# A change to a kernel

A Trainium2 kernel in raw Bass. Each change is traced through the code before it is run; then its result is given, and at the end why.

## The inputs

From the reference program:

~~~python
kernel_name = 'mk_gnn_preln_d2_gnn_r32_069f83'
~~~

The reference program's inputs, by name, type and shape:

~~~text
x: float32 [3125, 256]
src: int32 [50000]
dst: int32 [50000]
edge_type_16: int32 [50000]
edge_weight1: float32 [50000, 1]
L0_gnn_W_pool: float32 [256, 256]
L0_gnn_b_pool: float32 [256]
L0_gnn_W_self: float32 [256, 256]
L0_gnn_b_self: float32 [256]
L0_gnn_W_neigh: float32 [256, 256]
L0_gnn_b_neigh: float32 [256]
L1_gnn_task_embedding: float32 [256]
L1_gnn_edge_emb: float32 [16, 256]
L1_gnn_msg_W: float32 [256, 256]
L1_gnn_msg_b: float32 [256]
L1_gnn_att_W1: float32 [1024, 256]
L1_gnn_att_b1: float32 [256]
L1_gnn_att_W2: float32 [256, 1]
L1_gnn_att_b2: float32 [1]
L1_gnn_edge_scale: float32 []
L1_gnn_ma_W1: float32 [256, 512]
L1_gnn_ma_b1: float32 [512]
L1_gnn_ma_W2: float32 [512, 512]
L1_gnn_ma_b2: float32 [512]
L1_gnn_up_W1: float32 [512, 256]
L1_gnn_up_b1: float32 [256]
L1_gnn_up_W2: float32 [256, 256]
L1_gnn_up_b2: float32 [256]
L1_gnn_ua_W1: float32 [256, 512]
L1_gnn_ua_b1: float32 [512]
L1_gnn_ua_W2: float32 [512, 512]
L1_gnn_ua_b2: float32 [512]
L1_gnn_ln_g: float32 [256]
L1_gnn_ln_b: float32 [256]
~~~

## The kernel

This version passes the check below. Parts that the changes do not touch are left out, as marked.

~~~python
import concourse.bass as bass
from concourse import mybir
from contextlib import ExitStack
from itertools import count
def gnn_two_layers(nc, A, out):
    fp32, bf16, i32 = mybir.dt.float32, mybir.dt.bfloat16, mybir.dt.int32
    ALU, ACT, AX = mybir.AluOpType, mybir.ActivationFunctionType, mybir.AxisListType
    P = 128
    N, D = A["x"].shape
    E = A["src"].shape[0]
    TY = A["L1_gnn_edge_emb"].shape[0]
    WIN = P - TY
    NT = -(-N // WIN)
    LAST = N - (NT - 1) * WIN
    GN = 4
    NG = NT // GN
# ... lines 17 to 23 left out
    SG = 4
# ... lines 25 to 61 left out
    with top:
        def sbt(name, shape, dt, ctx=top):
            return ctx.enter_context(nc.sbuf_tensor(name, shape, dt))
        ps = top.enter_context(nc.psum_tensor("ps", [P, 8 * 512], fp32))
# ... lines 66 to 86 left out
        def bank(b, n=1):
            return ps[:, b * 512:(b + n) * 512]
# ... lines 89 to 108 left out
        with b1:
# ... lines 110 to 113 left out
            def sem(name):
                first_sems.append(nc.alloc_semaphore(name))
                return first_sems[-1]
# ... lines 117 to 174 left out
            def _(eng):
# ... lines 176 to 190 left out
                for i in range(NG):
                    for n, (k0, k1) in enumerate(halves_of(i)):
                        eng.wait_ge(hpo_ready, i + n + 1)
                        rows = slice((i * GN + k0) * WIN, (i * GN + k1) * WIN)
# ... lines 195 to 200 left out
            def _(eng):
# ... lines 202 to 207 left out
                eng.activation(wpT[:, :], bank(7), ACT.Copy).then_inc(wT_ready, 1)
# ... lines 209 to 212 left out
                for i in range(NG + 2):
# ... lines 214 to 221 left out
                    if 1 <= i <= NG:
# ... lines 223 to 226 left out
                        eng.activation(hT[(i - 1) % 2][:, :].rearrange("p (k c) -> p k c", k=GN), src, ACT.Copy).then_inc(hT_ready, 1)
# ... lines 228 to 278 left out
            def _(eng):
# ... lines 280 to 305 left out
                def scales(i):
                    g = slice(i * GN, (i + 1) * GN)
# ... lines 308 to 330 left out
        def has(g):
            return 0 <= g < NGR
        def wait(eng, sem, n):
            if n > 0:
                eng.wait_ge(sem, n)
# ... lines 336 to 339 left out
        def windows(eng, g):
            n = next(load_no)
            regs = [eng.alloc_register(name=f"win{n}_{k}") for k in range(SG)]
# ... lines 343 to 362 left out
        with b2:
# ... lines 364 to 607 left out
            def _(eng):
# ... lines 609 to 620 left out
                for n, w in enumerate((wsT, wn)):
                    eng.wait_ge(wT_ps, n + 1)
                    eng.activation(w[:, :], bank(n), ACT.Copy).then_inc(wT_ready, 1)
                eng.wait_ge(wT_ready, 2)
                for j in range(CH):
# ... lines 626 to 630 left out
                    eng.activation(weighted_at(j), row_at(j), ACT.Copy, scale=chain_w[:, j:j + 1]).then_inc(gw_ready, 1)
                    i = at(j, X_PUT, XS, NG)
                    if i is not None:
# ... lines 634 to 637 left out
                        eng.activation(hT[i % 2][:, :].rearrange("p (k c) -> p k c", k=GN), src, ACT.Copy).then_inc(hT_ready, 1)
# ... lines 639 to 645 left out
                eng.activation(carry, bank(5)[:, 0:D], ACT.Copy).then_inc(carried, 1)
# ... lines 647 to 786 left out
            def _(eng):
# ... lines 788 to 828 left out
                def split_nodes(part):
                    if part == 0:
                        after(eng.tensor_scalar(quo[:, :], own[:, :], 1.0 / WIN, 0.5 / WIN - 0.5, ALU.mult, ALU.add))
                        after(eng.tensor_copy(part_i[:, :], quo[:, :]))
                    if part == 1:
# ... lines 834 to 836 left out
                    if part == 2:
                        after(eng.tensor_scalar(off[:, :], low[:, :], 0.0, None, ALU.is_lt))
                        after(eng.tensor_tensor(quo[:, :], quo[:, :], off[:, :], ALU.subtract))
                    if part == 3:
                        after(eng.tensor_scalar(off[:, :], low[:, :], float(WIN), None, ALU.is_ge))
                        after(eng.tensor_tensor(quo[:, :], quo[:, :], off[:, :], ALU.add))
                    if part == 4:
# ... lines 844 to 858 left out
                def slots(part):
                    if part == 0:
# ... lines 861 to 864 left out
                    if part == 1:
                        after(eng.tensor_tensor(nsl[:, :], s_f[:, 1:NT + 1], s_f[:, 0:NT], ALU.subtract))
# ... lines 867 to 870 left out
                    if part == 2:
# ... lines 872 to 878 left out
                    if part == 3:
# ... lines 880 to 885 left out
                        after(eng.tensor_tensor(cp[:, :], jf[:, :], cp[:, :], ALU.subtract))
# ... lines 887 to 889 left out
                def batch(q):
# ... lines 891 to 895 left out
                    jj = slice(q * BJ, q * BJ + n)
# ... lines 897 to 900 left out
                def weights(part):
                    if part == 0:
# ... lines 903 to 908 left out
                    if part == 1:
# ... lines 910 to 921 left out
                    if part == 2:
# ... lines 923 to 927 left out
                        after(eng.tensor_tensor(rres, rsb, rpart[:, 0:D], ALU.subtract))
                    if part == 3:
                        after(eng.tensor_copy(rpart[:, D:2 * D], rres))
                        after(eng.tensor_tensor(rres2, rres, rpart[:, D:2 * D], ALU.subtract))
                        after(eng.tensor_copy(rpart[:, 2 * D:3 * D], rres2))
                    if part == 4:
# ... lines 934 to 936 left out
                    if part == 5:
                        eng.wait_ge(tps, 5)
                        eng.tensor_copy(em[:, :], bank(5)[0:TY, 0:D]).then_inc(em_taken, 1)
                def tie():
                    first = slice(0, 1)
# ... lines 942 to 950 left out
                def ends(part):
                    if part == 0:
                        eng.wait_ge(hot_used, NBJ)
                        eng.tensor_copy(cnt_n[:, :], bank(2)[0:WIN, 0:NT]).then_inc(cnt_taken, 1)
                    if part == 1:
# ... lines 956 to 961 left out
                        after(eng.tensor_tensor(end_f[:, :], end_f[:, :], end_t[:, :], ALU.subtract))
                        after(eng.tensor_tensor(end_f[:, :], bank(0)[0:WIN, 0:NT], end_f[:, :], ALU.add))
                    if part == 2:
# ... lines 965 to 969 left out
                        late = slice(GN, NT)
                        after(eng.scalar_tensor_tensor(out=end_t[:, late], in0=bank(0)[0:WIN, 2 * NT + GN:3 * NT], scalar=float(P * CH),
                                                       in1=end_f[:, late], op0=ALU.add, op1=ALU.subtract))
# ... lines 973 to 1017 left out
                    o = hf * (P + 1)
                    eng.tensor_tensor_scan(run[:, o + 1:o + P + 1], link[:, :], bank(4)[:, hf * P:(hf + 1) * P], -NEG,
                                           ALU.add, ALU.max).then_inc(ran, 1)
                eng.wait_ge(tied_ready, GN)
            for old in first_sems:
                nc.release_semaphore(old)
        chains.close()
        qw = sbt("qw", [P, NT * 3 * D], bf16)
        qw3 = qw[:, :].rearrange("p (w c) -> p w c", w=NT)
        lng = sbt("lng", [WIN, D], fp32)
        power = sbt("power", [WIN, 8], fp32)
        b34 = ExitStack()
        with b34:
            def s(name, shape, dt):
                return sbt(name, shape, dt, b34)
            def sem(name):
                return b34.enter_context(nc.semaphore(name))
            RING = 6
            LAG = 3
            KG = 2
            gbuf = s("gbuf", [P, (RING - 1) * SG * SW], fp32)
            gath = [gbuf[:, r * SG * SW:(r + 1) * SG * SW] for r in range(RING - 1)] + [attw[:, :]]
            pm = [gbuf[:, r * GN * 2 * D:(r + 1) * GN * 2 * D] for r in range(2)]
            h, hb, ngb = ([gbuf[0:WIN, (4 + 2 * n + r) * GN * D:(5 + 2 * n + r) * GN * D] for r in range(2)] for n in range(3))
            placed = s("placed", [P, 3 * SG * WIN], fp32)
            place = [placed[:, r * SG * WIN:(r + 1) * SG * WIN] for r in range(3)]
            qr = placed[0:WIN, 0:GN * D]
            qr3 = qr.rearrange("p (k d) -> p k d", k=GN)
            key = [wn[:, :].bitcast(bf16), s("key", [P, KG * GW], bf16)[:, :]]
            hot = [halves[:, 0:GW], halves[:, GW:2 * GW]]
            logit = [s(f"logit{r}", [P, SG], fp32) for r in range(3)]
            onec = cols[:, 0:1]
            ramp = bank(7)[:, AW:AW + P]
            pnum = bank(7)[:, AW + P:AW + P + 1]
            upb2, lnb, st, mv, ve, rs, nb = (acc[0:WIN, a:b] for a, b in zip(SMALL[:-2], SMALL[1:-1]))
            st3 = st.rearrange("p (t c) -> p t c", t=NT)
            mv3 = mv.rearrange("p (t c) -> p t c", t=NT)
            chosen = sem("chosen")
            mended = sem("mended")
            mend_out = sem("mend_out")
            merged = sem("merged")
            n_turned = sem("n_turned")
            n_put = sem("n_put")
            types_in = sem("types_in")
            consts_in = sem("consts_in")
            n_ready = sem("n_ready")
            x1_ready = sem("x1_ready")
            bn = sem("bn_b")
            power_set = sem("power_set")
            var_ready = sem("var_ready_b")
            rs_ready = sem("rs_ready_b")
            nb_ready = sem("nb_ready_b")
            h_ready = sem("h_ready_b")
            hb_ready = sem("hb_ready")
            hb_out = [sem(f"hb_out{r}") for r in range(2)]
            t_ready = sem("t_ready_b")
            hT_ready = sem("hT_ready_b")
            pm_ready = sem("pm_ready")
# ... lines 1076 to 1086 stand in the diff
            one_set = sem("one_set")
            ramp_set = sem("ramp_set")
            got = [sem(f"got1_{r}") for r in range(RING)]
            key_in = [sem(f"key_in{r}") for r in range(2)]
            hot_ready = sem("hot_ready")
            z_ready = sem("z_ready")
            p_added = sem("p_added")
            gelu_ready = sem("gelu_ready")
            logit_ready = sem("logit_ready")
            delta_ready = sem("delta_ready")
            ew_ready = sem("ew_ready")
            match_ready = sem("match_ready")
            place_ready = sem("place_ready")
            sums_ready = sem("sums_ready")
            summed = sem("summed1")
            u_ready = sem("u_ready4")
            u_out = sem("u_out4")
            em_in = sem("em_in")
            acc3 = acc[:, 0:NT * AW].rearrange("p (w c) -> p w c", c=AW)
            block = b34.enter_context(nc.Block())
            U0, US = 6, 7
            assert U0 + US * (NT // 2 - 1) + 1 < NGR
            def pair_of(g):
                return (g - U0) // US if g >= U0 and (g - U0) % US == 0 and (g - U0) // US < NT // 2 else None
            def nodes(n0, n1, half):
                return up[:, half * NT * WIN + n0:half * NT * WIN + n1]
            def pair_cols(p, half):
                return nodes(p * 2 * WIN, (p + 1) * 2 * WIN, half).rearrange("p (k n) -> p k n", k=2)
            NM = NT * WIN
            def tiles_of(i):
                first, last = i * GN * WIN // P, (i + 1) * GN * WIN // P
                return range(first, last if i < NG - 1 else -(-NM // P))
            def nodes_in(m):
                return min(P, NM - m * P)
            def by_act(i):
                return sum((len(tiles_of(n)) + 1) // 2 for n in range(i))
            def by_vec(i):
                return sum(len(tiles_of(n)) // 2 for n in range(i))
            def slots_in(g):
                return min(SG, USED - g * SG)
            def p_by_vector(g, k):
                return slots_in(g) == SG and k == SG - 1
            def gath3(r):
                return gath[r].rearrange("p (k c) -> p k c", k=SG)
            def node_rows_of(i):
                return first_rows(i) if i < 2 else ngb[i % 2]
            QE = 1
            qf = qw[:, QE * GN * (3 * D):].bitcast(fp32)
            o_row = GW * FLD
            nat = qf[0:NGR, 0:o_row]
# ... lines 1137 to 1142 stand in the diff
                return t.rearrange("p (k d) -> p k d", k=GN)
            def pm_parts(i):
                return [(0, len(tiles_of(i)))] if i < NG - 1 else [(0, 2), (2, 3), (3, 4)]
            assert len(tiles_of(NG - 1)) == GN and max(len(tiles_of(i)) for i in range(NG)) <= GN
            def put_all(eng):
                for r in range(2):
                    eng.wait_ge(hb_out[r], 16 * len(range(r, NG, 2)))
                    eng.wait_ge(pm_out[r], 16 * sum(len(pm_parts(i)) for i in range(r, NG, 2)))
            @block.sync
            def _(eng):
                eng.wait_ge(mended, 1)
                eng.dma_start(hist_d[P * CH + 1:P * CH + 1 + P, :], mend).then_inc(mend_out, 16)
                eng.wait_ge(ngot[1], 16 * GN)
                eng.dma_start(upb2, prow(A["L1_gnn_up_b2"], WIN)).then_inc(consts_in, 16)
                eng.dma_start(lnb, prow(A["L1_gnn_ln_b"], WIN)).then_inc(consts_in, 16)
                eng.dma_start(lng[:, :], prow(A["L1_gnn_ln_g"], WIN)).then_inc(consts_in, 16)
                for i in range(NG):
                    rows = slice(i * GN * WIN, (i + 1) * GN * WIN)
                    eng.wait_ge(hb_ready, i + 1)
                    eng.dma_start(hb_d[rows, :].rearrange("(k p) d -> p k d", p=WIN), rows_by_k(hb[i % 2])).then_inc(hb_out[i % 2], 16)
                    for k0, k1 in pm_parts(i):
                        eng.wait_ge(pm_a, by_act(i) + (k1 + 1) // 2)
                        eng.wait_ge(pm_v, by_vec(i) + k1 // 2)
                        m0, m1 = tiles_of(i)[k0], tiles_of(i)[k1 - 1] + 1
                        n = nodes_in(m1 - 1)
                        eng.dma_start(pm_d[m0 * P:(m1 - 1) * P + n, :].rearrange("(k p) d -> p k d", p=n),
                                      rows_by_k(pm[i % 2])[0:n, k0:k1, :]).then_inc(pm_out[i % 2], 16)
                    if i == REC_AT:
                        eng.wait_ge(nat_in, 16 * SG)
                        eng.dma_start(qw3[WIN:P, :, :], bc(rpart, NT)).then_inc(types_in, 16)
                    if i == FLD_AT:
                        eng.wait_ge(rows_ready, 2)
                        for d, t in ((node_row_d, row_n), (type_row_d, row_t)):
                            for g0, g1 in ((0, EVEN), (EVEN, NGR)):
                                eng.dma_start(d.rearrange("(g e) -> g e", g=NGR)[g0:g1, :], t[g0:g1, :]).then_inc(rows_out, 16)
                eng.wait_ge(rows_out, 64)
                eng.wait_ge(n_ready, NG)
                eng.dma_start(acc3[WIN:P, :, 0:D], bc(em[:, :], NT)).then_inc(em_in, 16)
                for n, g in enumerate(range(0, NGR, KG)):
                    if n >= 2:
                        eng.wait_ge(hot_ready, g - KG)
                    cols_n = (min(g + KG, NGR) - g) * GW
                    key_r = key[n % 2][:, 0:cols_n]
                    eng.dma_start(key_r[0:WIN, :], prow(node_row_d[g * GW:g * GW + cols_n], WIN)).then_inc(key_in[n % 2], 16)
                    eng.dma_start(key_r[WIN:P, :], prow(type_row_d[g * GW:g * GW + cols_n], TY)).then_inc(key_in[n % 2], 16)
                eng.wait_ge(types_in, 16)
                eng.wait_ge(em_in, 16)
                eng.wait_ge(consts_in, 48)
                put_all(eng)
            @block.gpsimd
            def _(eng):
                def root(i):
                    g = slice(i * GN, (i + 1) * GN)
                    eng.wait_ge(var_ready, i + 1)
                    eng.tensor_tensor(rs[:, g], ve[:, g], power[:, 0:GN], ALU.pow).then_inc(rs_ready, 1)
                eng.memset(power[:, :], -0.5).then_inc(power_set, 1)
                eng.wait_ge(power_set, 1)
                eng.wait_ge(fld_out, 16)
                eng.wait_ge(want_ready, 1)
                eng.wait_ge(want_in, 16)
                for k in range(SG):
                    eng.indirect_dma_start(nat[:, k * P * FLD:(k + 1) * P * FLD], None, slots_d,
                                           bass.IndirectOffsetOnAxis(ap=want[0:NGR, k:k + 1], axis=0)).then_inc(nat_in, 16)
                eng.wait_ge(mend_out, 16)
                node_rows(eng, 1, first_rows(1))
                for i in range(NG):
                    if i + 2 < NG:
                        if i >= 2:
                            eng.wait_ge(n_turned, i + 1)
                        node_rows(eng, i + 2, ngb[i % 2])
                    root(i)
                eng.wait_ge(n_ready, NG)
                eng.wait_ge(hb_ready, NG)
                eng.wait_ge(x_biased, NG)
                eng.memset(acc[0:WIN, :], 0.0).then_inc(acc_zero, 1)
                eng.wait_ge(n_turned, NG)
                eng.wait_ge(t_ready, NG)
                put_all(eng)
# ... lines 1221 to 1227 stand in the diff
                        eng.indirect_dma_start(gath3(g % RING)[:, k, 0:2 * D], None, pm_d[:, :],
                                               bass.IndirectOffsetOnAxis(ap=srcs[:, g * SG + k:g * SG + k + 1], axis=0))\
                           .then_inc(got[g % RING], 16)
            @block.tensor
            def _(eng):
                def choose():
                    for k in range(GN):
                        t = k
                        ins = eng.matmul(bank(0, 2)[0:WIN, k * D:(k + 1) * D], tied[:, t * WIN:(t + 1) * WIN], carry, start=True, stop=True)
                    ins.then_inc(chosen, 1)
                def turn_n(i):
                    if i == 0:
                        eng.wait_ge(merged, 1)
                    else:
# ... lines 1242 to 1248 stand in the diff
                                                node_rows_of(i)[:, k * D + hf * P:k * D + hf * P + P], ident[0:WIN, 0:WIN])
                    ins.then_inc(n_turned, 1)
                def neigh(i):
                    eng.wait_ge(n_put, i + 1)
                    if i >= 1:
                        eng.wait_ge(x1_ready, i)
                    for k in range(GN):
                        for hf in range(2):
                            at = (i * GN + k) * ACW0 + hf * WIN
                            ins = eng.matmul(bank(0, 2)[0:WIN, k * D:(k + 1) * D], acc[:, at:at + WIN],
                                             wn[:, hf * D:(hf + 1) * D], start=hf == 0, stop=hf == 1)
                    ins.then_inc(n_ready, 1)
                def turn_h(i):
                    eng.wait_ge(h_ready, i + 1)
                    if i >= 1:
                        eng.wait_ge(pm_a, by_act(i - 1) + 1)
                        eng.wait_ge(pm_v, by_vec(i - 1) + 1)
                    for k in range(GN):
                        for hf in range(2):
                            ins = eng.transpose(bank(4, 2)[:, k * 256 + hf * WIN:k * 256 + (hf + 1) * WIN],
                                                h[i % 2][:, k * D + hf * P:k * D + hf * P + P], ident[0:WIN, 0:WIN])
                    ins.then_inc(t_ready, 1)
                def messages(i):
                    eng.wait_ge(hT_ready, i + 1)
                    for k, m in enumerate(tiles_of(i)):
                        if i >= 1 and k == 2:
                            eng.wait_ge(pm_a, by_act(i))
                        if i >= 1 and k == 3:
                            eng.wait_ge(pm_v, by_vec(i))
                        n = nodes_in(m)
                        for half, w in enumerate((attw[:, 0:2 * D], mc[:, :])):
                            for hf in range(2):
                                ins = eng.matmul(bank(4 + k)[0:n, half * D:(half + 1) * D], nodes(m * P, m * P + n, hf),
                                                 w[:, hf * D:(hf + 1) * D], start=hf == 0, stop=hf == 1)
# ... lines 1283 to 1298 stand in the diff
                    eng.wait_ge(flds_ready, 1)
                    for f, b in enumerate((2, 3, 0)):
                        for k in range(SG):
                            ins = eng.transpose(bank(b)[:, k * NGR:(k + 1) * NGR],
                                                nat3[:, k * P:(k + 1) * P, f], ident[0:NGR, 0:NGR])
                        ins.then_inc(cols_ready, 1)
                def keep_warm(n, b=6):
                    for _ in range(n):
                        eng.matmul(bank(b)[:, 0:P], ident[:, :], ident[:, :], start=True, stop=True)
                choose()
                keep_warm(12)
                turn_n(0)
                neigh(0)
                keep_warm(10)
                turn_n(1)
                neigh(1)
                for i in range(NG):
                    if i == COL_AT:
                        turn_fields()
                    turn_h(i)
                    if i + 2 < NG:
                        turn_n(i + 2)
                    messages(i)
                    if i + 2 < NG:
                        neigh(i + 2)
                    if 1 <= i <= QE:
                        keys_q(i - 1)
# ... lines 1326 to 1332 stand in the diff
                    if has(g):
                        w = windows(eng, g)
                        wait(eng, logit_ready, g - 1)
                        if pair_of(g - 1) is not None:
                            eng.wait_ge(u_out, pair_of(g - 1) + 1)
                        eng.wait_ge(hot_ready, g + 1)
                        eng.wait_ge(got[r], n * (16 * SG) + 16 * slots_in(g))
                        for k in range(slots_in(g)):
                            to = bank(2 * (g % 2), 2)[:, k * D:(k + 1) * D]
                            for part in range(3):
                                ins = eng.matmul(to, hot[g % 2][:, k * P:(k + 1) * P],
                                           qw[:, bass.ds(w[k] * (3 * D) + part * D, D)], start=part == 0,
                                           stop=part == 2 and p_by_vector(g, k))
                            if not p_by_vector(g, k):
                                ins = eng.matmul(to, ident[:, :], gath3(r)[:, k, 0:D], start=False, stop=True)
                            if k == slots_in(g) - 1:
                                ins.then_inc(z_ready, 2 - k // 2)
                            elif k % 2 == 1:
                                ins.then_inc(z_ready, 1)
                    p = pair_of(g)
                    if p is not None:
                        eng.wait_ge(logit_ready, g)
                        for f in range(2):
                            to = bank(2 * ((g + 1) % 2))[:, f * ACW0:(f + 1) * ACW0]
                            for hf in range(2):
                                ins = eng.matmul(to, upw1[:, hf * D + f * P:hf * D + (f + 1) * P],
                                                 pair_cols(p, hf), start=hf == 0, stop=hf == 1)
                        ins.then_inc(u_ready, 1)
                    if has(g - 2):
                        q = (g - 2) % RING
                        eng.wait_ge(place_ready, g - 1)
                        for k in range(slots_in(g - 2)):
                            wait(eng, summed, (g - 3) * SG + k + 1)
                            if k == SG - 1:
                                eng.wait_ge(match_ready, min(g + 1, NGR))
                                eng.wait_ge(hot_ready, min(g + 2, NGR))
                            eng.matmul(bank(4 + k)[0:WIN, 0:AW], place[q % 3][:, k * WIN:(k + 1) * WIN],
                                       gath3(q)[:, k, D:SW], start=True, stop=True).then_inc(sums_ready, 1)
                over_groups(edge_step, RING, 2)
                eng.wait_ge(logit_ready, NGR - 1)
                keep_warm(8, 2 * ((NGR - 2) % 2))
            @block.scalar
            def _(eng):
                def put_n(i):
                    eng.wait_ge(n_turned, i + 1)
                    eng.activation(acc[:, i * GN * ACW0:(i + 1) * GN * ACW0].rearrange("p (k c) -> p k c", k=GN),
                                   bank(2, 2).rearrange("p (k c) -> p k c", k=GN)[:, :, 0:ACW0], ACT.Copy).then_inc(n_put, 1)
                def rows_h(i):
                    if i >= 2:
                        eng.wait_ge(t_ready, i - 1)
                        eng.wait_ge(hb_ready, i - 1)
                    eng.wait_ge(nb_ready, i + 1)
                    for k in range(GN):
                        t = i * GN + k
                        ins = eng.activation(h[i % 2][:, k * D:(k + 1) * D], x[:, t * D:(t + 1) * D], ACT.Relu,
                                             scale=rs[:, t:t + 1], bias=nb[:, t:t + 1])
                    ins.then_inc(h_ready, 1)
                def take(i, k):
                    if k == 0 and i >= 2:
                        eng.wait_ge(pm_out[i % 2], 16 * (i // 2))
                    m = tiles_of(i)[k]
# ... lines 1394 to 1405 stand in the diff
                for i in range(NG):
# ... lines 1407 to 1426 stand in the diff
                        for half in range(2):
                            eng.wait_ge(z_ready, g * 2 + half + 1)
                            if half == 1 and slots_in(g) == SG:
                                eng.wait_ge(p_added, g + 1)
                            zb = bank(2 * (g % 2) + half)
                            eng.activation(zb, zb, ACT.Gelu).then_inc(gelu_ready, 1)
                    p = pair_of(g)
                    if p is not None:
                        eng.wait_ge(u_ready, p + 1)
                        for f in range(2):
                            from_f = bank(2 * ((g + 1) % 2))[:, f * ACW0:(f + 1) * ACW0]
                            ins = eng.activation(pair_cols(p, f), from_f.rearrange("p (k n) -> p k n", k=2),
                                                 ACT.Identity, bias=c2[:, f:f + 1])
                        ins.then_inc(u_out, 1)
                    if has(g - 1):
                        q = (g - 1) % 3
                        eng.wait_ge(logit_ready, g)
                        eng.activation(logit[q][:, :], logit[q][:, :], ACT.Tanh, bias=b2c[:, :]).then_inc(delta_ready, 1)
                        eng.wait_ge(delta_ready, g)
                        eng.activation(logit[q][:, :], logit[q][:, :], ACT.Identity, scale=esc[:, :], bias=onec).then_inc(ew_ready, 1)
                        eng.wait_ge(ew_ready, g)
                        eng.wait_ge(match_ready, g)
                        for k in range(slots_in(g - 1)):
                            at = place[q][:, k * WIN:(k + 1) * WIN]
                            ins = eng.activation(at, at, ACT.Copy, scale=logit[q][:, k:k + 1])
                        ins.then_inc(place_ready, 1)
                over_groups(edge_step, RING, 1)
            @block.vector
            def _(eng):
                eng.memset(onec, 1.0).then_inc(one_set, 1)
                def merge():
                    eng.wait_ge(ngot[0], 16 * GN)
                    eng.wait_ge(chosen, 1)
                    for k in range(GN):
                        nk = node_rows_of(0)[:, k * D:(k + 1) * D]
                        ins = eng.scalar_tensor_tensor(out=nk, in0=bank(0, 2)[0:WIN, k * D:(k + 1) * D],
                                                       scalar=keep[:, k:k + 1], in1=nk, op0=ALU.add, op1=ALU.max)
                    ins.then_inc(merged, 1)
                def mend_rows():
                    eng.wait_ge(mend_in, 16)
                    eng.tensor_tensor(mend, mend, carry, ALU.max).then_inc(mended, 1)
                def rows_x(i):
                    eng.wait_ge(n_ready, i + 1)
                    xg = x[:, i * GN * D:(i + 1) * GN * D]
                    eng.tensor_tensor(xg, bank(0, 2)[0:WIN, :], xg, ALU.add).then_inc(x1_ready, 1)
                    eng.wait_ge(x1_ready, i + 1)
                    for t in range(i * GN, (i + 1) * GN):
                        ins = eng.bn_stats(st3[:, t, :], x[:, t * D:(t + 1) * D])
                    ins.then_inc(bn, 1)
                    eng.wait_ge(bn, 2 * i + 1)
                    for t in range(i * GN, (i + 1) * GN):
                        ins = eng.bn_aggr(mv3[:, t, :], st3[:, t, :])
                    ins.then_inc(bn, 1)
                    eng.wait_ge(bn, 2 * i + 2)
                    g = slice(i * GN, (i + 1) * GN)
                    eng.tensor_scalar(ve[:, g], mv3[:, g, 1], 1e-5, None, ALU.add).then_inc(var_ready, 1)
                def shifts(i):
                    g = slice(i * GN, (i + 1) * GN)
                    eng.wait_ge(rs_ready, i + 1)
                    eng.scalar_tensor_tensor(out=nb[:, g], in0=mv3[:, g, 0], scalar=-1.0, in1=rs[:, g],
                                             op0=ALU.mult, op1=ALU.mult).then_inc(nb_ready, 1)
                def take(i, k):
                    if k == 1 and i >= 2:
                        eng.wait_ge(pm_out[i % 2], 16 * (i // 2))
                    if k >= len(tiles_of(i)):
                        return
                    m = tiles_of(i)[k]
                    n = nodes_in(m)
                    eng.wait_ge(pm_ready, m + 1)
                    eng.tensor_copy(pm[i % 2][0:n, k * 2 * D:(k + 1) * 2 * D], bank(4 + k)[0:n, :]).then_inc(pm_v, 1)
                def biases(i):
                    if i == 0:
                        eng.wait_ge(consts_in, 48)
                    if i >= 2:
                        eng.wait_ge(hb_out[i % 2], 16 * (i // 2))
                    eng.wait_ge(h_ready, i + 1)
                    eng.tensor_tensor(rows_by_k(hb[i % 2]), rows_by_k(h[i % 2]), bc(upb2, GN), ALU.add).then_inc(hb_ready, 1)
                    xg = x3[:, i * GN:(i + 1) * GN, :]
                    eng.tensor_tensor(xg, xg, bc(lnb, GN), ALU.add).then_inc(x_biased, 1)
                def slot_fields():
                    e1 = nat3[:, :, 1]
                    e1k = e1.rearrange("p (k e) -> p k e", k=SG)
                    eng.wait_ge(nat_in, 16 * SG)
                    eng.wait_ge(w0_ready, 1)
                    eng.tensor_tensor(e1k, e1k, bi(w0, P), ALU.subtract).then_inc(fld_step, 1)
                    eng.wait_ge(fld_step, 1)
                    eng.tensor_copy(row_n, e1).then_inc(flds_ready, 1)
                    eng.tensor_copy(row_t, nat3[:, :, 2]).then_inc(rows_ready, 2)
                def take_fields():
                    for f, b in enumerate((2, 3, 0)):
                        eng.wait_ge(cols_ready, f + 1)
# ... lines 1518 to 1531 stand in the diff
                shifts(0)
                for i in range(NG):
                    if i == COL_AT:
                        take_fields()
                    eng.wait_ge(t_ready, i + 1)
                    for hf in range(2):
                        ins = eng.tensor_copy(nodes(i * GN * WIN, (i + 1) * GN * WIN, hf).rearrange("p (k n) -> p k n", k=GN),
                                              bank(4, 2).rearrange("p (k c) -> p k c", k=GN)[:, :, hf * WIN:(hf + 1) * WIN])
                    ins.then_inc(hT_ready, 1)
# ... lines 1541 to 1554 stand in the diff
                    n, at = g // KG, g % KG * GW
                    eng.wait_ge(key_in[n % 2], (n // 2 + 1) * 32)
                    eng.tensor_tensor(hot[g % 2], key[n % 2][:, at:at + GW], pnum.to_broadcast([P, GW]), ALU.is_equal).then_inc(hot_ready, 1)
                eng.wait_ge(pm_v, by_vec(NG))
                eng.wait_ge(pm_a, by_act(NG))
# ... lines 1560 to 1589 stand in the diff
                        eng.tensor_tensor(zk, zk, gath3(r)[:, SG - 1, 0:D], ALU.add).then_inc(p_added, 1)
                    if has(g):
                        for k in range(slots_in(g)):
                            if k % 2 == 0:
                                eng.wait_ge(gelu_ready, g * 2 + k // 2 + 1)
                            zk = bank(2 * (g % 2), 2)[:, k * D:(k + 1) * D]
                            ins = eng.tensor_tensor_reduce(gath3(r)[:, k, 0:D], zk, w2b[:, :], 1.0, 0.0, ALU.mult, ALU.add, logit[r % 3][:, k:k + 1])
                        ins.then_inc(logit_ready, 1)
                over_groups(edge_step, RING, LAG)
        b5 = ExitStack()
        with b5:
            def s(name, shape, dt):
                return sbt(name, shape, dt, b5)
            def s2(name, shape, dt, n=2):
                return [sbt(f"{name}{r}", shape, dt, b5) for r in range(n)]
            def sem(name):
                return b5.enter_context(nc.semaphore(name))
            GW4 = GN * WIN
            deg = s("deg", [WIN, NT], fp32)
            rd = s("rd", [WIN, NT], fp32)
            dg = s2("dg", [P, GW4], fp32)
            HI = P - 32
            u = s2("u", [P, 2 * GW4], fp32)
            hb = qw[0:WIN, 0:2 * NT * D].bitcast(fp32)
            y = s2("y_c", [WIN, GN * D], fp32, 3)
            st = s("st_c", [WIN, NT * 6], fp32)
            mv = s("mv_c", [WIN, NT * 2], fp32)
            ve = s("ve_c", [WIN, NT], fp32)
            rs = s("rs_c", [WIN, NT], fp32)
            nb = s("nb_c", [WIN, NT], fp32)
            st3 = st[:, :].rearrange("p (t c) -> p t c", t=NT)
            mv3 = mv[:, :].rearrange("p (t c) -> p t c", t=NT)
            hb_in = [sem(f"hb_in{i}") for i in range(NG)]
            rd_ready = sem("rd_ready")
            dg_ready = sem("dg_ready")
            scaled = sem("scaled")
            tt_ps = sem("tt_ps")
            tt_out = sem("tt_out")
            u_ps = sem("u_ps")
            u_ready = sem("u_ready")
            ge_ready = sem("ge_ready")
            y_ps = sem("y_ps")
            y_ready = sem("y_ready")
            bn = sem("bn_c")
            var_ready = sem("var_ready_c")
            rs_ready = sem("rs_ready_c")
            nb_ready = sem("nb_ready_c")
            yn_ready = sem("yn_ready")
            gained = sem("gained")
            out_ready = sem("out_ready")
            stored = sem("stored")
            block = b5.enter_context(nc.Block())
            def group(t, i):
                return t[:, i * GN * D:(i + 1) * GN * D]
            parts = [[(0, GN)]] * (NG - 1) + [[(0, GN // 2), (GN // 2, GN)]]
            @block.sync
            def _(eng):
                for i in range(NG):
# ... lines 1648 to 1664 left out
            def _(eng):
                for i in range(NG):
                    g = slice(i * GN, (i + 1) * GN)
# ... lines 1668 to 1717 left out
            def _(eng):
                def diagonal(i):
                    eng.wait_ge(tt_out, i + 1)
                    for k in range(GN):
                        t = i * GN + k
                        ins = eng.activation(dg[i % 2][0:WIN, k * WIN:(k + 1) * WIN], ident[0:WIN, 0:WIN], ACT.Copy, scale=rd[:, t:t + 1])
                    ins.then_inc(dg_ready, 1)
                def take_types(i):
# ... lines 1726 to 1728 left out
                    eng.activation(dg[i % 2][HI:P, :], bank(i % 2)[HI:P, 0:GW4], ACT.Copy).then_inc(tt_out, 1)
# ... lines 1730 to 1751 left out
            def _(eng):
# ... lines 1753 to 1769 left out
                def rows_y(i):
# ... lines 1771 to 1785 left out
                    g = slice(i * GN, (i + 1) * GN)
                    eng.tensor_scalar(ve[:, g], mv3[:, g, 1], 1e-5, None, ALU.add).then_inc(var_ready, 1)
                def shifts(i):
                    g = slice(i * GN, (i + 1) * GN)
# ... lines 1790 to 1831 left out
~~~

## The check

Each version is built for the chip and then run in the instruction-level simulator with its race detector on. The run must end, and the outputs must be finite and agree with the reference within bounds. A version can fail by a data race, a semaphore race, a deadlock, NaN or inf, wrong values, a read of memory that it has not written, or a refusal by the build. The simulator fills memory that was never written with NaN and refuses most reads of bytes that still belong to an earlier tile.

## Change 1, to the kernel above

~~~diff
--- before.py
+++ after.py
@@ -1076,11 +1076,11 @@
             pm_a = sem("pm_a")
             pm_v = sem("pm_v")
             pm_out = [sem(f"pm_out{r}") for r in range(2)]
-            q_ready = sem("q_ready")
-            q_hi = sem("q_hi")
-            q_res = sem("q_res")
-            q_mid = sem("q_mid")
-            q_low = sem("q_low")
+            q_ready = sem("q_ready_h")
+            q_hi = sem("q_hi_h")
+            q_res = sem("q_res_h")
+            q_mid = sem("q_mid_h")
+            q_low = sem("q_low_h")
             x_biased = sem("x_biased")
             acc_zero = sem("acc_zero")
             fld_step = sem("fld_step")
@@ -1137,6 +1137,12 @@
             nat3 = nat.rearrange("p (e f) -> p e f", f=FLD)
             row_n, row_t = (qf[0:NGR, c:c + GW // 2].bitcast(bf16) for c in (o_row, o_row + GW // 2))
             REC_AT, FLD_AT, COL_AT = 2, 4, NG - 1
+            def q_pair(u):
+                return rows_by_k(bank((2 if u // 2 < QE else 2 * (u // 2 % 2)) + u % 2)[0:WIN, :])
+            def q_part(u, part):
+                return qw3[0:WIN, 2 * u:2 * u + 2, part * D:(part + 1) * D]
+            def q_left(u):
+                return qr3[:, 2 * (u % 2):2 * (u % 2) + 2, :]
             def q_bank(i):
                 return bank(2, 2) if i < QE else bank(2 * (i % 2), 2)
             def rows_by_k(t):
@@ -1221,7 +1227,7 @@
                 eng.wait_ge(cols_taken, FLD)
                 for g in range(NGR):
                     if g == RING - 1:
-                        eng.wait_ge(q_ready, NG)
+                        eng.wait_ge(q_ready, 2 * NG)
                     if g >= RING:
                         eng.wait_ge(sums_ready, (g - RING + 1) * SG)
                     for k in range(slots_in(g)):
@@ -1242,7 +1248,7 @@
                         eng.wait_ge(ngot[i % 4], (i // 4 + 1) * (16 * GN))
                         eng.wait_ge(n_put, i)
                     if 4 <= i < QE + 4:
-                        eng.wait_ge(q_res, i - 3)
+                        eng.wait_ge(q_res, 2 * (i - 3))
                     for k in range(GN):
                         for hf in range(2):
                             ins = eng.transpose(bank(2, 2)[:, k * 256 + hf * WIN:k * 256 + (hf + 1) * WIN],
@@ -1283,16 +1289,17 @@
                         ins.then_inc(pm_ready, 1)
                 def keys_q(i):
                     if i >= 2:
-                        eng.wait_ge(q_res, i - 1)
+                        eng.wait_ge(q_res, 2 * (i - 1))
                     if i < QE:
                         eng.wait_ge(n_put, min(NG, i + 4))
-                        wait(eng, q_res, i)
+                        wait(eng, q_res, 2 * i)
                     for k in range(GN):
                         at = (i * GN + k) * WIN
                         for hf in range(2):
                             ins = eng.matmul(q_bank(i)[0:WIN, k * D:(k + 1) * D], nodes(at, at + WIN, hf),
                                              attw[:, (2 + hf) * D:(3 + hf) * D], start=hf == 0, stop=hf == 1)
-                    ins.then_inc(q_ready, 1)
+                        if k % 2 == 1:
+                            ins.then_inc(q_ready, 1)
                 def turn_fields():
                     eng.wait_ge(n_put, NG)
                     eng.wait_ge(x1_ready, NG)
@@ -1326,7 +1333,7 @@
                 eng.wait_ge(cols_taken, FLD)
                 for i in range(QE, NG):
                     keys_q(i)
-                eng.wait_ge(q_low, NG)
+                eng.wait_ge(q_low, 2 * NG)
                 eng.wait_ge(pm_a, by_act(NG))
                 eng.wait_ge(pm_v, by_vec(NG))
                 def edge_step(g, r, n):
@@ -1394,12 +1401,12 @@
                     n = nodes_in(m)
                     eng.wait_ge(pm_ready, m + 1)
                     eng.activation(pm[i % 2][0:n, k * 2 * D:(k + 1) * 2 * D], bank(4 + k)[0:n, :], ACT.Copy).then_inc(pm_a, 1)
-                def q_high(i):
-                    eng.wait_ge(q_ready, i + 1)
-                    eng.activation(qw3[0:WIN, i * GN:(i + 1) * GN, 0:D], rows_by_k(q_bank(i)[0:WIN, :]), ACT.Copy).then_inc(q_hi, 1)
-                def q_middle(i):
-                    eng.wait_ge(q_res, i + 1)
-                    eng.activation(qw3[0:WIN, i * GN:(i + 1) * GN, D:2 * D], qr3, ACT.Copy).then_inc(q_mid, 1)
+                def q_high(u):
+                    eng.wait_ge(q_ready, u + 1)
+                    eng.activation(q_part(u, 0), q_pair(u), ACT.Copy).then_inc(q_hi, 1)
+                def q_middle(u):
+                    eng.wait_ge(q_res, u + 1)
+                    eng.activation(q_part(u, 1), q_left(u), ACT.Copy).then_inc(q_mid, 1)
                 put_n(0)
                 put_n(1)
                 rows_h(0)
@@ -1407,20 +1414,22 @@
                     if i + 2 < NG:
                         put_n(i + 2)
                     if 2 <= i <= QE + 1:
-                        q_middle(i - 2)
+                        q_middle(2 * (i - 2))
+                        q_middle(2 * (i - 2) + 1)
                     take(i, 0)
                     if i + 1 < NG:
                         rows_h(i + 1)
                     take(i, 2)
                     if 1 <= i <= QE:
-                        q_high(i - 1)
+                        q_high(2 * (i - 1))
+                        q_high(2 * (i - 1) + 1)
                 eng.wait_ge(cols_ready, FLD)
                 eng.wait_ge(rows_out, 64)
-                for i in range(QE, NG + 1):
-                    if i < NG:
-                        q_high(i)
-                    if i > QE:
-                        q_middle(i - 1)
+                for u in range(2 * QE, 2 * NG + 1):
+                    if u < 2 * NG:
+                        q_high(u)
+                    if u > 2 * QE:
+                        q_middle(u - 1)
                 eng.wait_ge(one_set, 1)
                 def edge_step(g, r, n):
                     if has(g):
@@ -1518,14 +1527,13 @@
                         src = bank(b)[:, 0:SG * NGR].rearrange("p (k g) -> p g k", k=SG)
                         to = srcs[:, :].rearrange("p (g k) -> p g k", k=SG) if f == 0 else edgef4[:, :, {2: 0, 1: 1}[f], :]
                         eng.tensor_copy(to, src).then_inc(cols_taken, 1)
-                def q_residue(i):
-                    wait(eng, q_low, i)
-                    eng.wait_ge(q_hi, i + 1)
-                    eng.tensor_tensor(qr3, rows_by_k(q_bank(i)[0:WIN, :]), qw3[0:WIN, i * GN:(i + 1) * GN, 0:D], ALU.subtract).then_inc(q_res, 1)
-                def q_lowest(i):
-                    eng.wait_ge(q_mid, i + 1)
-                    win = slice(i * GN, (i + 1) * GN)
-                    eng.tensor_tensor(qw3[0:WIN, win, 2 * D:3 * D], qr3, qw3[0:WIN, win, D:2 * D], ALU.subtract).then_inc(q_low, 1)
+                def q_residue(u):
+                    wait(eng, q_low, u - 1)
+                    eng.wait_ge(q_hi, u + 1)
+                    eng.tensor_tensor(q_left(u), q_pair(u), q_part(u, 0), ALU.subtract).then_inc(q_res, 1)
+                def q_lowest(u):
+                    eng.wait_ge(q_mid, u + 1)
+                    eng.tensor_tensor(q_part(u, 2), q_left(u), q_part(u, 1), ALU.subtract).then_inc(q_low, 1)
                 merge()
                 mend_rows()
                 rows_x(0)
@@ -1541,14 +1549,16 @@
                     if i + 1 < NG:
                         rows_x(i + 1)
                     if 2 <= i <= QE + 1:
-                        q_lowest(i - 2)
+                        q_lowest(2 * (i - 2))
+                        q_lowest(2 * (i - 2) + 1)
                     take(i, 1)
                     if i + 1 < NG:
                         shifts(i + 1)
                     biases(i)
                     take(i, 3)
                     if 1 <= i <= QE:
-                        q_residue(i - 1)
+                        q_residue(2 * (i - 1))
+                        q_residue(2 * (i - 1) + 1)
                     if i == FLD_AT - 1:
                         slot_fields()
                 def match_keys(g):
@@ -1560,30 +1570,41 @@
                 eng.tensor_copy(ramp, iof[:, :]).then_inc(ramp_set, 1)
                 eng.tensor_copy(pnum, pcol[:, 0:1]).then_inc(ramp_set, 1)
                 eng.wait_ge(ramp_set, 2)
-                for i in range(QE, NG):
-                    q_residue(i)
-                    if i == NG - 1:
+                for u in range(2 * QE, 2 * NG + 1):
+                    if u < 2 * NG:
+                        q_residue(u)
+                    if u == 2 * NG - 1:
                         match_keys(0)
-                    q_lowest(i)
-                eng.wait_ge(q_low, NG)
+                    if u > 2 * QE:
+                        q_lowest(u - 1)
+                eng.wait_ge(q_low, 2 * NG)
                 eng.wait_ge(types_in, 16)
                 eng.wait_ge(acc_zero, 1)
                 put_all(eng)
                 def edge_step(g, r, n):
-                    if has(g - LAG):
+                    here = slots_in(g - LAG) if has(g - LAG) else 0
+                    if here:
                         w = windows(eng, g - LAG)
-                        for k in range(slots_in(g - LAG)):
+                    def add_sum(k):
+                        if k < here:
                             to = acc[0:WIN, bass.ds(w[k] * AW, AW)]
                             eng.wait_ge(sums_ready, (g - LAG) * SG + k + 1)
                             wait(eng, summed, (g - LAG) * SG + k)
                             eng.tensor_tensor(to, bank(4 + k)[0:WIN, 0:AW], to, ALU.add).then_inc(summed, 1)
+                    add_sum(0)
                     if has(g):
                         e0 = g * (2 * SG)
                         eng.tensor_tensor(gath3(r)[:, :, 2 * D:SW], bc(ramp[:, 0:TY], SG), bi(edgef[:, e0:e0 + SG], TY), ALU.is_equal)
+                    add_sum(1)
+                    if has(g):
+                        if here:
+                            eng.wait_ge(sums_ready, (g - LAG) * SG + here)
                         eng.tensor_tensor(place[r % 3][:, :].rearrange("p (k t) -> p k t", k=SG), bc(ramp[:, 0:WIN], SG),
                                           bi(edgef[:, e0 + SG:e0 + 2 * SG], WIN), ALU.is_equal).then_inc(match_ready, 1)
+                    add_sum(2)
                     if has(g + 1):
                         match_keys(g + 1)
+                    add_sum(3)
                     if has(g) and slots_in(g) == SG:
                         eng.wait_ge(z_ready, g * 2 + 2)
                         zk = bank(2 * (g % 2), 2)[:, (SG - 1) * D:SG * D]
~~~

### Trace

1. The diff in order.
- The q semaphores get new string names; the Python names stay.
- `q_pair`, `q_part` and `q_left` are new: unit `u` is two windows, one PSUM bank, half of `qr3`.
- gpsimd waits `q_ready` for 2*NG.
- `turn_n` and `keys_q` double their `q_res` counts; `keys_q` increments `q_ready` after k=1 and k=3.
- Tensor waits `q_low` for 2*NG.
- Scalar `q_high`/`q_middle` go per unit, in the early loop and the late one.
- Vector `q_residue`/`q_lowest` go per unit, in both loops, with `match_keys(0)` moved.
- Vector `edge_step` spreads the four sums between the `is_equal` instructions. It touches `acc`, banks 4 to 7, `ramp` (bank 7), `gath`, `place`, `sums_ready`, `summed`, `match_ready` and `hot_ready`.

2. Unit to bank. `bank(0, 2)[0:WIN, k * D:(k + 1) * D]` with GN=4 over 1024 columns gives D=256, so one bank holds two windows. For i=0 (below QE=1) `q_pair(0)` and `q_pair(1)` are banks 2 and 3. For i=1 units 2 and 3 are banks 2 and 3; for i=2 units 4 and 5 are banks 0 and 1. This agrees with `q_bank`.

3. Operand shape. `rows_by_k` ends with `k=GN`, so `q_pair(u)` is [WIN, 4, 128], while `q_part(u, 0)` and `q_left(u)` are [WIN, 2, 256]. Is the data wrong? Each has 512 elements per partition and the bank is contiguous, so walking 4x128 visits columns 0 to 511 in the order that 2x256 does. The values pair correctly if only counts matter. The printed lines do not show whether the builder demands equal shapes, so this stays a risk and not a finding.

4. `keys_q` bank reuse. For i=2 the wait is `q_res` 2. The last q use of the other bank pair is none, so that is loose but harmless. For i=3 the wait is 4, meaning residues 0 to 3, and units 2 and 3 were the users of banks 2 and 3. `turn_n(4)` waits `q_res` 2, units 0 and 1. The residue waited for `q_hi`, so the scalar read is finished too. Incrementing after k=1 lets scalar read bank 2 while TensorE writes bank 3, which are different banks. Matmuls complete in program order, so `q_ready` u+1 really covers unit u.

5. Reuse of `q_left`. `q_residue(u)` overwrites half u%2, last read by `q_middle(u-2)` and `q_lowest(u-2)`. The wait is `wait(eng, q_low, u - 1)`; q_low reaches u-1 when `q_lowest(u-2)` completes, and that one waited `q_mid` u-1. Units 0 and 1 have distinct halves and need none. This closes for u=2 (wait 1), u=3 (wait 2) and u=2*NG-1 (wait 2*NG-2).

6. Is there a cycle in the late loops? Vector: residue 2, residue 3, lowest 2, residue 4, lowest 3. Scalar: high 2, high 3, middle 2, high 4, middle 3. Residue 4 needs `q_low` 3 (lowest 2, earlier on Vector) and `q_hi` 5 (high 4, which follows middle 2, which needs `q_res` 3). All come from earlier work. `keys_q(3)` needs `q_res` 4, residue 3. At the end, u=2*NG issues only middle and lowest for 2*NG-1. Totals are 2*NG for `q_ready` and `q_low`, as the new waits ask. `match_keys(0)` needs `key_in`, fed by sync without any late q wait. No cycle.

7. Early loop: at i=1 `q_high(0)`, `q_high(1)`, `q_residue(0)`, `q_residue(1)`; at i=2 both middles and both lowests. Each wait matches unit+1. It closes.

8. `edge_step`, `acc` and counts. `add_sum(k)` keeps `wait(eng, summed, (g - LAG) * SG + k)` and the order 0,1,2,3, so `summed` still rises in the same sequence. `e0` is set in the first `has(g)` block and used in the second, with the same condition.

9. `place` reuse. Slot r%3 was last read by TensorE for group g-3. The new `eng.wait_ge(sums_ready, (g - LAG) * SG + here)` precedes the overwrite, and LAG is 3. That closes it.

10. Bank 7. `ramp = bank(7)[:, AW:AW + P]` is in the same bank as TensorE's k=3 output, `bank(4 + k)[0:WIN, 0:AW]`. The Trainium skill, in its PSUM page, says a TensorE write and a VectorE read of one bank and quadrant at once collide even at disjoint columns, so an order is needed. Which Vector instructions read bank 7? The type `is_equal` (`ramp[:, 0:TY]`), the place `is_equal` (`ramp[:, 0:WIN]`), `match_keys` through `pnum`, and `add_sum(3)`.

11. First trip with sums, g=3 on Vector. `here` is 4 and `add_sum(0)` waits `sums_ready` 1. Next comes the type `is_equal`, with no wait between. TensorE's step 2 handles group 0: k=0 gives `sums_ready` 1, then k=1, k=2, and for k=3 it waits `match_ready` 3 and `hot_ready` 4. Vector's step 2 met both, with its place `is_equal` and `match_keys(3)`. The `summed` wait is not positive there. So the k=3 matmul into bank 7 may run while Vector, knowing only `sums_ready` 1, reads `ramp` in bank 7.

12. Does another wait order that pair? Before the change all four sums came first, so `sums_ready` 4 preceded the type read. Now the full wait stands after `add_sum(1)`, just before the place `is_equal`. The `z_ready` wait of step 2 needs TensorE's `edge_step(2)` matmuls for `z`, which are issued before the group 0 sums, so it does not cover k=3. `gelu_ready` 5 and 6 follow `z_ready` and add nothing about the sums. In the other direction TensorE waits only for `match_ready` 3, not for step 3's type read. The pair is unordered both ways.

13. Middle trip g=10: `add_sum(0)` waits `sums_ready` 29; TensorE's bank 7 matmul for group 7 is increment 32 and waits `match_ready` 10, `hot_ready` 11 and `summed` 28, all from Vector steps up to 9. It is the same hole. It recurs wherever `has(g)` holds and group g-3 has four slots. Partitions 0 to WIN-1 overlap the all-partition ramp read, so quadrants are shared.

14. Remaining bank 7 reads. The place `is_equal` and `match_keys(g + 1)` come after the full `sums_ready` wait. The next bank 7 matmul waits `hot_ready` g+2 and `summed` through k=3 of the previous group. These close, and no deadlock arises: step g's full wait needs the k=3 matmul, which needs only Vector step g-1.

15. Weighing. The q pipeline closes on its counts. The 4x128 against 2x256 view could be refused at build, but nothing printed decides that. The type `is_equal` reading `ramp` in bank 7 beside TensorE's fourth sum matmul is unordered from g=3 on, whatever the schedule. The forecast is a PSUM bank race between TensorE and VectorE.

Verdict before the run: it fails with a data race (chance of passing: 7 in 100).

### Result

The version failed with a data race.

~~~text
PsumBankConflict: PSUM bank conflict (core 0): DVE READ(ps) and the earlier PE WRITE(ps) both use PSUM bank 7, partitions 0-31, and nothing orders them: the earlier instruction is PE instruction #1184 and engine DVE is only synchronized with PE instructions through #1181.
Prior Instruction I-7479 :  PE Matmult wait:S[hot_ready]>=4 out=[dt.float32@ps_set+3584:[[4096, 112], [1, 272]]] in=[dt.float32@gbuf_set+1840:[[10560, 128], [1, 272]], dt.float32@placed_set+336:[[1344, 128], [1, 112]]] start_tensor_calc=True stop_tensor_calc=True tile_size=(128, 128) tile_position=(0, 0)  update:S[sums_ready]++1
Current Instruction I-20054 : DVE TensorTensor out=[dt.float32@gbuf_set+6848:[[10560, 128], [528, 4], [1, 16]]] in=[dt.float32@ps_set+3856:[[4096, 128], [0, 4], [1, 16]], dt.float32@edgef_set+24:[[840, 128], [1, 4], [0, 16]]] op=AluOpType.is_equal 
~~~

## Trying a fix

Step 11 found this. PE #1184 is group 0's k=3 matmul (`hot_ready` 4, bank 7); I-20054 is step 3's type `is_equal` on `ramp`, with DVE synchronized only through #1181, group 0's k=0. The full `sums_ready` wait must precede that read.

~~~diff
--- before.py
+++ after.py
@@ -1595,9 +1595,9 @@
                     if has(g):
                         e0 = g * (2 * SG)
+                        if here:
+                            eng.wait_ge(sums_ready, (g - LAG) * SG + here)
                         eng.tensor_tensor(gath3(r)[:, :, 2 * D:SW], bc(ramp[:, 0:TY], SG), bi(edgef[:, e0:e0 + SG], TY), ALU.is_equal)
                     add_sum(1)
                     if has(g):
-                        if here:
-                            eng.wait_ge(sums_ready, (g - LAG) * SG + here)
                         eng.tensor_tensor(place[r % 3][:, :].rearrange("p (k t) -> p k t", k=SG), bc(ramp[:, 0:WIN], SG),
                                           bi(edgef[:, e0 + SG:e0 + 2 * SG], WIN), ALU.is_equal).then_inc(match_ready, 1)
~~~

At g=3 the type read now waits `sums_ready` 4, so the bank 7 matmul is finished; the next one waits `match_ready` 4, after both `ramp` reads. The place write stays behind the same wait. The fourth matmul needs only sums from step g-1, so no cycle arises. The interleaved sums stay. What remains is a later fault that the stop hid, or wrong values from the 4x128 against 2x256 views. Chance of passing: 88 in 100.

The patched version passed the check.

The run confirms that the pair is now ordered in the simulator; the patched version was not run on a chip. The patch cures the fault. It gives up the overlap of the type `is_equal` and `add_sum(1)` with the later sum matmuls, but keeps the sums interleaved. The forecast's "needs only sums from step g-1" is false: that matmul also waits `match_ready` g, `hot_ready` g+1 and `place_ready` g-2.

## Why change 1 failed

The rule comes from the message and the Trainium skill's PSUM page: a TensorE write and a VectorE read must not meet in one bank and quadrant, even at disjoint columns. Before the change all four sums came first in Vector's `edge_step`, so the last sum's `sums_ready` wait protected the type read.

On a chip. The page gives PSUM_COLLISION and wrong read data when the two overlap, so a chip would be harmed whenever the timing brings them together. That timing was not run.

The trace in hindsight. Steps 10 to 12 decided it. Step 12 is false in "TensorE waits only for `match_ready` 3": that matmul also waits `hot_ready` 4, as step 11 itself says, and `place_ready` 1 stands before the loop. None of these orders the type read, so the finding stands. Step 14's "needs only Vector step g-1" leaves out the same matmul's wait for `place_ready` g-2, which comes from ScalarE; that increment belongs to group g-3 and needs nothing from Vector's step g, so the absence of a deadlock stands. Step 13's 29, 32, 10, 11 and 28 recount correctly.

The doubt in step 3, the 4x128 view against 2x256, is settled for the build and the simulator: the patched version keeps those lines and passes. It also keeps the q pipeline and the spread sums, so the closures of steps 4 to 9 meet no objection there. No second fault was named.

To carry over. When work is interleaved so that a full semaphore wait moves later, check each instruction left before it for operands in a PSUM bank and quadrant that TensorE may still be writing, including constants parked in unused columns of that bank.
